# A change to a kernel

A Trainium2 kernel in Tile. Each change is traced through the code before it is run; then its result is given, and at the end why.

## The inputs

From the reference program:

~~~python
kernel_name = 'mk_adj_resnorm_d2_adj_512_c99611'
def setup_inputs(seed: int = 0):
    np.random.seed(seed)
    _w = jnp.asarray
    def _rec_inputs():
        import jax
        import jax.numpy as jnp
        _gk = jax.random.key(seed)
        x = -0.0002928 + 1 * jax.random.normal(jax.random.fold_in(_gk, 1), (128, 128, 512), jnp.float32)
        _a = jax.random.bernoulli(jax.random.fold_in(_gk, 2), 0.125, (128, 128, 128))
        adj = _a
        return x, adj
    x, adj = _rec_inputs()
    def _L0_gnn_setup():
        import jax, jax.numpy as jnp
        import numpy as np
        QUERY_DIM = 512
        HEADS = 4
        DIM_HEAD = 64
        INNER = HEADS * DIM_HEAD
        B, N = (4, 2048)
        key = jax.random.key(seed)
        ks = jax.random.split(key, 6)
        s = 1.0 / np.sqrt(QUERY_DIM)
        x = jax.random.normal(ks[0], (B, N, QUERY_DIM), dtype=jnp.float32)
        adjacency_mask = jax.random.randint(ks[1], (B, N, N), 0, 2) > 0
        Wq = jax.random.normal(ks[2], (QUERY_DIM, INNER), dtype=jnp.float32) * s
        Wk = jax.random.normal(ks[3], (QUERY_DIM, INNER), dtype=jnp.float32) * s
        Wv = jax.random.normal(ks[4], (QUERY_DIM, INNER), dtype=jnp.float32) * s
        Wo = jax.random.normal(ks[5], (INNER, QUERY_DIM), dtype=jnp.float32) * (1.0 / np.sqrt(INNER))
        bo = jnp.zeros((QUERY_DIM,), dtype=jnp.float32)
        return {'x': x, 'adjacency_mask': adjacency_mask, 'Wq': Wq, 'Wk': Wk, 'Wv': Wv, 'Wo': Wo, 'bo': bo}
    _L0_gnn_all = _L0_gnn_setup()
    _L0_gnn_in = {k: v for k, v in _L0_gnn_all.items() if k in ('Wq', 'Wk', 'Wv', 'Wo', 'bo', )}
    del _L0_gnn_all
    def _L1_gnn_setup():
        import jax, jax.numpy as jnp
        import numpy as np
        EMB = 512
        HEADS = 8
        HEAD_DIM = 64
        INNER = HEADS * HEAD_DIM
        B, S = (2, 2048)
        SCALE = HEAD_DIM ** (-0.5)
        MIN_SCORE = -1000000000.0
        LN_EPS = 1e-05
        key = jax.random.key(seed)
        ks = jax.random.split(key, 6)
        x = jax.random.normal(ks[0], (B, S, EMB), dtype=jnp.float32)
        graph_mask = jax.random.uniform(ks[1], (B, S, S)) < 0.05
        gamma = jnp.ones((EMB,), jnp.float32)
        beta = jnp.zeros((EMB,), jnp.float32)
        w_qkv = jax.random.normal(ks[2], (3 * INNER, EMB), jnp.float32) * EMB ** (-0.5)
        w_out = jax.random.normal(ks[3], (EMB, INNER), jnp.float32) * INNER ** (-0.5)
        b_out = jnp.zeros((EMB,), jnp.float32)
        return {'x': x, 'graph_mask': graph_mask, 'gamma': gamma, 'beta': beta, 'w_qkv': w_qkv, 'w_out': w_out, 'b_out': b_out}
    _L1_gnn_all = _L1_gnn_setup()
    _L1_gnn_in = {k: v for k, v in _L1_gnn_all.items() if k in ('gamma', 'beta', 'w_qkv', 'w_out', 'b_out', )}
    del _L1_gnn_all
    return {
        "x": x,
        "adj": adj,
        "L0_gnn_Wq": _L0_gnn_in["Wq"],
        "L0_gnn_Wk": _L0_gnn_in["Wk"],
        "L0_gnn_Wv": _L0_gnn_in["Wv"],
        "L0_gnn_Wo": _L0_gnn_in["Wo"],
        "L0_gnn_bo": _L0_gnn_in["bo"],
        "L1_gnn_gamma": _L1_gnn_in["gamma"],
        "L1_gnn_beta": _L1_gnn_in["beta"],
        "L1_gnn_w_qkv": _L1_gnn_in["w_qkv"],
        "L1_gnn_w_out": _L1_gnn_in["w_out"],
        "L1_gnn_b_out": _L1_gnn_in["b_out"],
    }
~~~

## The kernel

This version passes the check below.

~~~python
from contextlib import ExitStack
import numpy as np
import concourse.bass as bass
import concourse.tile as tile
from concourse import mybir
from concourse._compat import with_exitstack
from concourse.masks import make_identity
F32 = mybir.dt.float32
U8 = mybir.dt.uint8
AF = mybir.ActivationFunctionType
ALU = mybir.AluOpType
AX = mybir.AxisListType
PSUM = bass.MemoryType.PSUM
P = 128
D = 64
G = 2
EPS = 1e-5
NEG0 = -float(np.finfo(np.float32).max)
NEG1 = -1e9
SCALE = D ** -0.5
@with_exitstack
def kernel_body(ctx: ExitStack, tc: tile.TileContext, x, adj, wq, wk, wv, wo, bo,
                            gamma, beta, w_qkv, w_out, b_out, out):
    nc = tc.nc
    B, N, E = x.shape
    KC = E // P
    NG = B // G
    T = G * N
    INNER = (wq.shape[1], w_out.shape[1])
    HEADS = (INNER[0] // D, INNER[1] // D)
    const = ctx.enter_context(tc.tile_pool(name="const", bufs=1))
    one = ctx.enter_context(tc.tile_pool(name="one", bufs=1))
    two = ctx.enter_context(tc.tile_pool(name="two", bufs=2))
    three = ctx.enter_context(tc.tile_pool(name="three", bufs=3))
    six = ctx.enter_context(tc.tile_pool(name="six", bufs=6))
    dram = ctx.enter_context(tc.tile_pool(name="dram", bufs=2, space=bass.MemoryType.DRAM))
    ps_mm = ctx.enter_context(tc.tile_pool(name="ps_mm", bufs=4, space=PSUM))
    ps_st = ctx.enter_context(tc.tile_pool(name="ps_st", bufs=1, space=PSUM))
    ctx.enter_context(tc.manual_schedule())
    def mm_tile(name):
        return ps_mm.tile([P, 512], F32, tag="mm", name=name)
    later, latest = [], []
    def flush(what=later):
        while what:
            what.pop(0)()
    R, M = {}, {}
    spare = []
    def spare_rows(pool, tag, n):
        rows_n = pool.tile([P, n, E], F32, tag=tag, name=f"raw_{tag}_{len(spare)}")
        spare.extend(rows_n[:, i] for i in range(n))
    for i in range(4):
        spare_rows(six, "r", 2)
    for tag, n in (("qk1", 4), ("v1", 2), ("xT1", 2)):
        spare_rows(one, tag, n)
    def load(g):
        if g >= NG:
            return
        R[g] = six.tile([P, G, E], F32, tag="r", name=f"r_{g}")
        M[g] = six.tile([P, G, N], U8, tag="m", name=f"m_{g}")
        nc.sync.dma_start(R[g], x[g * G:(g + 1) * G].rearrange("b n e -> n b e"))
        nc.sync.dma_start(M[g], adj[g * G:(g + 1) * G].rearrange("b i j -> i b j"))
    R[0] = six.tile([P, G, E], F32, tag="r", name="r_0")
    M[0] = six.tile([P, G, N], U8, tag="m", name="m_0")
    for b in range(G):
        nc.sync.dma_start(R[0][:, b], x[b])
    ident = const.tile([P, P], F32, name="ident")
    make_identity(nc, ident)
    eye = const.tile([P, P], U8, name="eye")
    nc.vector.tensor_copy(eye, ident)
    mhalf = const.tile([P, 4], F32, name="mhalf")
    nc.gpsimd.memset(mhalf, -0.5)
    HF = INNER[0] // 2
    w0 = const.tile([P, KC, 2, 3, HF], F32, name="w0")
    ws0 = const.tile([P, 3, KC // 2, 3, HF], F32, name="ws0")
    for h in range(2):
        for i, w in enumerate((wq, wk, wv)):
            nc.sync.dma_start(w0[:, :, h, i, :], w[:, h * HF:(h + 1) * HF].rearrange("(c p) f -> p c f", p=P))
    nc.sync.dma_start(M[0], adj[:G].rearrange("b i j -> i b j"))
    load(1)
    wo0 = const.tile([P, INNER[0] // P, E], F32, name="wo0")
    nc.sync.dma_start(wo0, wo.rearrange("(c p) f -> p c f", p=P))
    bias0 = const.tile([P, E], F32, name="bias0")
    nc.sync.dma_start(bias0, bo[None, :].to_broadcast([P, E]))
    bias1 = const.tile([P, E], F32, name="bias1")
    w1 = const.tile([P, KC, 3 * INNER[1]], F32, name="w1")
    wo1 = const.tile([P, INNER[1] // P, E], F32, name="wo1")
    gb_raw = const.tile([2 * KC, P], F32, name="gb_raw")
    gb = const.tile([P, 2 * KC], F32, name="gb")
    setup = []
    def load_transposed(dst, src, name, scaled=0):
        rows, cols = src.shape
        raws = []
        for r in range(rows // P):
            raw = spare.pop(0)
            nc.sync.dma_start(raw, src[r * P:(r + 1) * P, :])
            raws.append(raw)
        def part(r):
            raw = raws[r]
            pt = mm_tile(f"{name}t_{r}")
            for c in range(cols // P):
                nc.tensor.transpose(pt[:, c * P:(c + 1) * P], raw[:, c * P:(c + 1) * P], ident)
            to = dst[:, :, r * P:(r + 1) * P]
            pt = pt.rearrange("p (c f) -> p c f", f=P)
            if r * P < scaled:
                nc.scalar.activation(to, pt, AF.Copy, scale=SCALE)
            elif r % 2:
                nc.scalar.copy(to, pt)
            else:
                nc.vector.tensor_copy(to, pt)
        setup.extend(lambda r=r: part(r) for r in range(rows // P))
    nc.sync.dma_start(gb_raw[:KC], gamma.rearrange("(c p) -> c p", p=P))
    nc.sync.dma_start(gb_raw[KC:], beta.rearrange("(c p) -> c p", p=P))
    def turn_gamma_beta():
        pt = mm_tile("gb_t")
        nc.tensor.transpose(pt[:, :2 * KC], gb_raw, ident[:2 * KC, :2 * KC])
        nc.vector.tensor_copy(gb, pt[:, :2 * KC])
    I1 = INNER[1]
    KH = KC // 2
    w1qk = w1[:, :, :2 * I1].rearrange("p c (t h f) -> p c t h f", t=2, h=2)
    w1v = w1[:, :, 2 * I1:].rearrange("p c (h f) -> p c h f", h=2)
    wsqk = const.tile([P, 3, KH, 2, I1 // 2], F32, name="wsqk")
    wsv = const.tile([P, 3, KH, I1 // 2], F32, name="wsv")
    def combine(eng, *sets):
        for n in range(4):
            for b11, b12, b21, b22, t2, t3, t4 in sets:
                o, a, b = ((b12, b12, b11), (t2, b22, b12), (t3, t2, b11), (t4, b21, t2))[n]
                eng.tensor_tensor(o, a, b, op=ALU.subtract)
    def weight_sums(w, ws):
        sets = []
        for c in range(KH):
            if w is w1qk:
                quarters = [w[:, d, :, h] for d in (c, KH + c) for h in range(2)]
            else:
                quarters = [w[:, d, h] for d in (c, KH + c) for h in range(2)]
            sets.append((*quarters, *(ws[:, i, c] for i in range(3))))
        combine(nc.vector, *sets)
    def weight_sums_0(eng, lo, hi):
        combine(eng, tuple(t.rearrange("p c t f -> p c (t f)") for t in (
            *(w0[:, c:c + KH, h, lo:hi] for c in (0, KH) for h in range(2)),
            *(ws0[:, i, :, lo:hi] for i in range(3)))))
    WSO = tuple(const.tile([P, 3, i // P // 2, E // 2], F32, name=f"wso{l}") for l, i in enumerate(INNER))
    def weight_sums_out(l):
        hk = INNER[l] // P // 2
        w = (wo0, wo1)[l]
        combine(nc.vector, (*(w[:, c:c + hk, h * E // 2:(h + 1) * E // 2] for c in (0, hk) for h in range(2)),
                            *(WSO[l][:, i] for i in range(3))))
    load_transposed(w1, w_qkv, "w_qkv", scaled=INNER[1])
    setup.append(turn_gamma_beta)
    load_transposed(wo1, w_out, "w_out")
    setup.append(setup.pop(-3))
    nc.sync.dma_start(bias1, b_out[None, :].to_broadcast([P, E]))
    WO = (wo0, wo1)
    RATIO, XT, QK, V, QKV = {}, {}, {}, {}, {}
    def put(t, name):
        scr = dram.tile(list(t.shape), F32, tag=name.split("_")[0], name=name)
        nc.sync.dma_start(scr, t)
        return scr
    def fetch(dst, scr):
        src = scr.rearrange("(a r) q x -> r q a x", r=32)
        for q in range(4):
            nc.sync.dma_start(dst[32 * q:32 * q + 32], src[:, q])
    SCR, RAW = {}, {}
    def turn(l, g):
        if not 0 <= g < NG:
            return
        t = one.tile([P, 4, G * KC * 32], F32, tag="turned", bufs=2, name=f"turned{l}_{g}")
        for b in range(G):
            nc.vector.transpose(t.rearrange("p a (b c i) -> p a b c i", b=G, c=KC)[:, :, b],
                                R[g][:, b].rearrange("p (c a i) -> p a c i", a=4, i=32))
        SCR[l] = put(t, f"scr{l}_{g}")
    def arrive(l, g):
        if not 0 <= g < NG:
            return
        RAW[l] = one.tile([P, 4, G, KC, 32], F32, tag="raw", name=f"raw{l}_{g}")
        fetch(RAW[l].rearrange("p a b c i -> p a (b c i)"), SCR[l])
    def transposed(g):
        xT = XT[0, g] = one.tile([P, KC, T], F32, tag="xT0", name=f"xT0_{g}")
        for b in range(G):
            pt = mm_tile(f"xt{g}_{b}")
            for c in range(KC):
                nc.tensor.transpose(pt[:, c * N:(c + 1) * N], R[g][:, b, c * P:(c + 1) * P], ident)
            (nc.scalar.copy, nc.vector.tensor_copy)[b](xT[:, :, b * N:(b + 1) * N],
                                                       pt.rearrange("p (c n) -> p c n", c=KC))
        if g > 0:
            sums(0, g)
    def in_order(g):
        if not 0 <= g < NG:
            return
        xT = XT[0, g] = one.tile([P, KC, T], F32, tag="xT0", name=f"xT0_{g}")
        for b in range(G):
            nc.scalar.copy(xT[:, :, b * N:(b + 1) * N].rearrange("p c (a j) -> p a c j", a=4),
                           RAW[0][:, :, b])
    def finish(g, half):
        if not 0 <= g < NG:
            return
        raw = RAW[1]
        if half == 0:
            XT[1, g] = one.tile([P, KC, T], F32, tag="xT1", name=f"xT1_{g}")
        xT = XT[1, g]
        for c in range(half * KH, (half + 1) * KH):
            nc.scalar.activation(xT[:, c, :].rearrange("p (b a j) -> p b a j", b=G, a=4),
                                 raw[:, :, :, c, :].rearrange("p a b j -> p b a j"),
                                 AF.Identity, bias=gb[:, KC + c:KC + c + 1], scale=gb[:, c:c + 1])
        if half == 1:
            sums(1, g)
    def finish_direct(g):
        xT = XT[1, g] = one.tile([P, KC, T], F32, tag="xT1", name=f"xT1_{g}")
        for b in range(G):
            pt = mm_tile(f"ht{g}_{b}")
            for c in range(KC):
                nc.tensor.transpose(pt[:, c * N:(c + 1) * N], R[g][:, b, c * P:(c + 1) * P], ident)
            for c in range(KC):
                o, i = xT[:, c, b * N:(b + 1) * N], pt[:, c * N:(c + 1) * N]
                scale, bias = gb[:, c:c + 1], gb[:, KC + c:KC + c + 1]
                if b == 0:
                    nc.scalar.activation(o, i, AF.Identity, bias=bias, scale=scale)
                else:
                    nc.vector.tensor_scalar(o, i, scale, bias, op0=ALU.mult, op1=ALU.add)
        sums(1, g)
    def sums(l, g):
        if not 0 <= g < NG:
            return
        xs = XS[l, g] = one.tile([P, 4, KH, N], F32, tag=f"xs{l}", name=f"xs{l}_{g}")
        halves_sums(xs, XT[l, g].rearrange("p (h c) (b n) -> p b h c n", h=2, b=2))
    def halves_sums(xs, a):
        s1, s2, s3, s4 = (xs[:, i] for i in range(4))
        for o, a0, a1, op in ((s1, a[:, 1, 0], a[:, 1, 1], ALU.add),
                              (s2, s1, a[:, 0, 0], ALU.subtract),
                              (s4, a[:, 0, 1], s2, ALU.subtract),
                              (s3, a[:, 0, 0], a[:, 1, 0], ALU.subtract)):
            nc.gpsimd.tensor_tensor(o, a0, a1, op=op)
    XS, ACC, EV = {}, {}, {}
    INTO = {1: ("a", True), 2: ("c", True), 6: ("a", False), 5: ("f", True), 7: ("a", False),
            4: ("a", False), 3: ("f", False)}
    def product(kind, g, i):
        if not 0 <= g < NG:
            return
        xT = XT[1, g].rearrange("p (h c) (b n) -> p b h c n", h=2, b=2)
        xs = XS[1, g]
        left = {1: xT[:, 0, 0], 2: xT[:, 0, 1], 3: xs[:, 3], 4: xT[:, 1, 1], 5: xs[:, 0],
                6: xs[:, 1], 7: xs[:, 2]}[i]
        w, ws = (w1qk, wsqk) if kind == "qk" else (w1v, wsv)
        def right(c):
            return {1: lambda: w[:, c, :, 0] if kind == "qk" else w[:, c, 0],
                    2: lambda: w[:, KH + c, :, 0] if kind == "qk" else w[:, KH + c, 0],
                    3: lambda: w[:, KH + c, :, 1] if kind == "qk" else w[:, KH + c, 1],
                    4: lambda: ws[:, 2, c], 5: lambda: w[:, c, :, 1] if kind == "qk" else w[:, c, 1],
                    6: lambda: ws[:, 0, c], 7: lambda: ws[:, 1, c]}[i]()
        which, first = INTO[i]
        if first and which == "c":
            ACC[kind, which] = mm_tile(f"{kind}{which}_{g}")
        elif first:
            ACC[kind, which] = ps_st.tile([P, 512], F32, tag=which, name=f"{kind}{which}_{g}")
        acc = ACC[kind, which]
        if kind == "qk":
            todo = [(acc[:, (t * 2 + j) * P:(t * 2 + j + 1) * P], right(c)[:, t, j * P:(j + 1) * P],
                     left[:, c], c) for t in range(2) for j in range(2) for c in range(KH)]
        else:
            todo = [(acc[:, :I1 // 2], left[:, c], right(c), c) for c in range(KH)]
        for n, (o, lhsT, rhs, c) in enumerate(todo):
            nc.tensor.matmul(o, lhsT, rhs, start=first and n == 0, stop=n == len(todo) - 1,
                             skip_group_check=True)
        taken(kind, g, i, acc)
    def taken(kind, g, i, acc):
        if i == 1:
            if kind == "qk":
                QK[1, g] = one.tile([P, 2 * I1 // P, T], F32, tag="qk1", name=f"qk1_{g}")
            else:
                V[1, g] = one.tile([P, G, I1], F32, tag="v1", name=f"v1_{g}")
        n = 512 if kind == "qk" else I1 // 2
        src = acc[:, :n]
        def whole(b, h):
            if kind == "qk":
                return QK[1, g].rearrange("p (t h j) n -> p t h j n", t=2, h=2)[:, :, h, :, b * N:(b + 1) * N]
            return V[1, g][:, b, h * n:(h + 1) * n]
        def like(ap, b, h):
            return ap.rearrange("p (t j n) -> p t j n", t=2, j=2) if kind == "qk" else ap
        if i in (1, 5, 6):
            e = one.tile([P, 512], F32, tag=f"e{i}", name=f"e{kind}{i}_{g}")[:, :n]
            EV[kind, i] = e
            nc.scalar.copy(e, src)
        elif i == 4:
            nc.scalar.copy(whole(1, 0), like(src, 1, 0))
        elif i in (2, 3, 7):
            b, h, e = {2: (0, 0, 1), 3: (0, 1, 6), 7: (1, 1, 5)}[i]
            nc.vector.tensor_add(whole(b, h), like(src, b, h), like(EV[kind, e], b, h))
    def product_0(g, *which):
        if not 0 <= g < NG:
            return
        xT = XT[0, g].rearrange("p (h c) (b n) -> p b h c n", h=2, b=2)
        xs = XS[0, g]
        for i in which:
            left = {1: xT[:, 0, 0], 2: xT[:, 0, 1], 3: xs[:, 3], 4: xT[:, 1, 1], 5: xs[:, 0],
                    6: xs[:, 1], 7: xs[:, 2]}[i]
            right = {1: w0[:, :KH, 0], 2: w0[:, KH:, 0], 3: w0[:, KH:, 1], 4: ws0[:, 2],
                     5: w0[:, :KH, 1], 6: ws0[:, 0], 7: ws0[:, 1]}[i]
            bank, first = INTO[i]
            if i == 1:
                QKV[g] = two.tile([P, G, 2, 3, P], F32, tag="qkv0", name=f"qkv0_{g}")
            if first and bank == "c":
                ACC[0, bank] = mm_tile(f"c0_{g}")
            elif first:
                ACC[0, bank] = ps_st.tile([P, 512], F32, tag=f"{bank}0", name=f"{bank}0_{g}")
            acc = ACC[0, bank]
            todo = [(t, c) for t in range(3) for c in range(KH)]
            for n, (t, c) in enumerate(todo):
                lhsT, rhs = (right[:, c, t], left[:, c]) if t < 2 else (left[:, c], right[:, c, t])
                nc.tensor.matmul(acc[:, t * P:(t + 1) * P], lhsT, rhs, start=first and n == 0,
                                 stop=n == len(todo) - 1, skip_group_check=True)
            src = acc[:, :3 * P]
            def whole(b, h):
                return QKV[g][:, b, h].rearrange("p t n -> p (t n)")
            if i in (1, 5, 6):
                EV[0, i] = one.tile([P, 512], F32, tag=f"e{i}", name=f"e0_{i}_{g}")[:, :3 * P]
                nc.scalar.copy(EV[0, i], src)
            elif i == 4:
                nc.scalar.copy(whole(1, 0), src)
            else:
                b, h, e = {2: (0, 0, 1), 3: (0, 1, 6), 7: (1, 1, 5)}[i]
                nc.vector.tensor_add(whole(b, h), src, EV[0, e])
    def plain_0(*what):
        xT = XT[0, 0]
        for kind, i in what:
            acc = mm_tile(f"plain_{kind}{i}")[:, :2 * P]
            for c in range(KC):
                lhsT, rhs = ((xT[:, c, i * N:(i + 1) * N], w0[:, c, :, 2]) if kind == 2 else
                             (w0[:, c, i, kind], xT[:, c]))
                nc.tensor.matmul(acc, lhsT, rhs, start=c == 0, stop=c == KC - 1)
            acc = acc.rearrange("p (x n) -> p x n", x=2)
            if kind == 0:
                nc.scalar.activation(QKV[0][:, :, i, 0], acc, AF.Copy, scale=SCALE)
            elif kind == 1:
                nc.vector.tensor_copy(QKV[0][:, :, i, 1], acc)
            else:
                nc.scalar.copy(QKV[0][:, i, :, 2], acc)
    def out_product(l, g, *which):
        if not 0 <= g < NG:
            return
        aT = AT[l, g]
        hk = INNER[l] // P // 2
        w, ws = WO[l], WSO[l]
        EH = E // 2
        for i in which:
            sums_at = {3: 3, 5: 0, 6: 1, 7: 2}
            left = (SO[l, g][:, sums_at[i]] if i in sums_at else
                    {1: aT[:, 0, :hk], 2: aT[:, 0, hk:], 4: aT[:, 1, hk:]}[i])
            right = {1: w[:, :hk, :EH], 2: w[:, hk:, :EH], 3: w[:, hk:, EH:], 4: ws[:, 2],
                     5: w[:, :hk, EH:], 6: ws[:, 0], 7: ws[:, 1]}[i]
            bank, first = INTO[i]
            if first and bank == "c":
                ACC["o", bank] = mm_tile(f"oc{l}_{g}")
            elif first:
                ACC["o", bank] = ps_st.tile([P, 512], F32, tag=(bank, f"{bank}0")[l == 1 or g >= NG - 2],
                                          name=f"o{bank}{l}_{g}")
            acc = ACC["o", bank][:, :EH]
            for c in range(hk):
                nc.tensor.matmul(acc, left[:, c], right[:, c], start=first and c == 0, stop=c == hk - 1,
                                 skip_group_check=True)
            b, h = {1: (0, 0), 2: (0, 0), 6: (0, 1), 3: (0, 1), 5: (1, 1), 7: (1, 1), 4: (1, 0)}[i]
            part = R[g][:, b, h * EH:(h + 1) * EH]
            nc.vector.tensor_add(part, acc, part)
    SM, TOTAL, NMAX, PT, AT, SO = {}, {}, {}, {}, {}, {}
    K0, K1 = HEADS[0] // 2, HEADS[1] // 2
    PARTS = (0, 1, 2)
    def group_of(s, part):
        g = s - (3 if part else 1)
        return g if 0 <= g < NG else None
    def scores(s):
        made = {}
        for part in PARTS:
            g = group_of(s, part)
            if g is None:
                continue
            if part == 1:
                ps = [ps_st.tile([P, 512], F32, tag=t, name=f"sc{part}_{g}_{t}") for t in ("a0", "f0")]
            else:
                ps = [mm_tile(f"sc{part}_{g}_{i}") for i in range(2)]
            ps = [x.rearrange("p (k n) -> p k n", n=N) for x in ps]
            if part == 0:
                for b in range(G):
                    for h in range(HEADS[0]):
                        r = slice((h % 2) * D, (h % 2 + 1) * D)
                        q_, k_ = (QKV[g][r, b, h // 2, i, :] for i in range(2))
                        nc.tensor.matmul(ps[h % 2][:, b * K0 + h // 2, :], q_, k_, start=True, stop=True)
            else:
                t = slice((part - 1) * N, part * N)
                for h in range(HEADS[1]):
                    r = slice((h % 2) * D, (h % 2 + 1) * D)
                    q_, k_ = (QK[1, g][r, i * K1 + h // 2, t] for i in range(2))
                    nc.tensor.matmul(ps[h % 2][:, h // 2, :], q_, k_, start=True, stop=True)
            made[part] = ps
        return made
    def with_self(g):
        if 0 <= g < NG:
            nc.vector.tensor_tensor(M[g], M[g], eye[:, None, :].to_broadcast([P, G, N]), op=ALU.max)
    def cleared(s, *parts):
        for part in parts:
            if group_of(s, part) is not None:
                sm = SM[part] = one.tile([P, 2, K1, N], F32, tag=f"sm{part}", name=f"sm{part}_{s}")
                nc.gpsimd.memset(sm, NEG1 if part else NEG0)
    def masked(made, s, *parts):
        for part in parts:
            g = group_of(s, part)
            if g is None:
                continue
            for i in range(2):
                if part == 0:
                    mask = M[g][:, :, None, :].to_broadcast([P, G, K0, N])
                    o, sc = (x.rearrange("p (b k) n -> p b k n", b=G) for x in (SM[0][:, i], made[0][i]))
                else:
                    mask = M[g][:, part - 1, None, :].to_broadcast([P, K1, N])
                    o, sc = SM[part][:, i], made[part][i]
                nc.vector.copy_predicated(o, mask, sc)
    def maxima(s, *parts):
        for part in parts:
            if group_of(s, part) is not None:
                NMAX[part] = one.tile([P, 2, K1], F32, tag=f"nmax{part}", name=f"nmax{part}_{s}")
                nc.vector.tensor_reduce(NMAX[part], SM[part], AX.X, ALU.max, negate=True)
                TOTAL[part] = one.tile([P, 2, K1], F32, tag=f"total{part}", name=f"total{part}_{s}")
    def exps(s, part, *halves):
        if group_of(s, part) is None:
            return
        sm, nmax, total = SM[part], NMAX[part], TOTAL[part]
        for i in halves:
            for k in range(K1):
                nc.scalar.activation(sm[:, i, k, :], sm[:, i, k, :], AF.Exp, bias=nmax[:, i, k:k + 1],
                                     accum_out=total[:, i, k:k + 1])
    def normalised(s, *parts):
        for part in parts:
            if group_of(s, part) is None:
                continue
            rec = one.tile([P, 2, K1], F32, tag=f"rec{part}", name=f"rec{part}_{s}")
            nc.vector.reciprocal(rec, TOTAL[part])
            nc.gpsimd.tensor_tensor(SM[part], SM[part], rec[:, :, :, None].to_broadcast([P, 2, K1, N]),
                                    op=ALU.mult)
    def turned_tile(s, part):
        pT = PT[group_of(s, part), part] = one.tile([P, 4, 2 * K1, 32], F32, tag=f"pT{part}",
                                                    name=f"pT{part}_{s}")
        return pT
    def blocks(s, *parts):
        for part in parts:
            if group_of(s, part) is not None:
                t = one.tile([P, 4, 2 * K1 * 32], F32, tag="turned", bufs=2, name=f"turnedp{part}_{s}")
                nc.vector.transpose(t.rearrange("p q (h r) -> p q h r", r=32),
                                    SM.pop(part).rearrange("p i k (q r) -> p q (i k) r", r=32))
                SCR["p", part] = put(t, f"scrp{part}_{s}")
    def probs_arrive(s, *parts):
        for part in parts:
            if group_of(s, part) is not None:
                fetch(turned_tile(s, part).rearrange("p a h i -> p a (h i)"), SCR.pop(("p", part)))
    def blocks_direct(s, *parts):
        for part in parts:
            if group_of(s, part) is None:
                continue
            sm, pT = SM.pop(part), turned_tile(s, part)
            for i in range(2):
                pt = mm_tile(f"pt{part}_{s}_{i}")
                for k in range(K1):
                    nc.tensor.transpose(pt[:, k * N:(k + 1) * N], sm[:, i, k, :], ident)
                (nc.scalar.copy, nc.vector.tensor_copy)[i](
                    pT[:, :, i * K1:(i + 1) * K1, :].rearrange("p a h r -> p h a r"),
                    pt.rearrange("p (h a r) -> p h a r", h=K1, a=4))
    def attend(s, *parts):
        for part in parts or PARTS:
            l = min(part, 1)
            g = s - (2, 4)[l]
            if not 0 <= g < NG:
                continue
            K = (K0, K1)[l]
            if part != 2:
                AT[l, g] = one.tile([P, G, K, N], F32, tag=f"aT{l}", name=f"aT{l}_{g}")
            pT = PT.pop((g, part))
            if part == 2:
                pm = mm_tile(f"av{part}_{g}")
            else:
                pm = ps_st.tile([P, 512], F32, tag="af"[part], name=f"av{part}_{g}")
            pm = pm.rearrange("p (k n) -> p k n", n=N)
            for b in range(G) if l == 0 else (part - 1,):
                for h in range(HEADS[l]):
                    i, kk = h % 2, h // 2
                    at = b * K0 + kk if l == 0 else kk
                    v = (QKV[g][:, b, kk, 2, i * D:(i + 1) * D] if l == 0
                         else V[1, g][:, b, h * D:(h + 1) * D])
                    nc.tensor.matmul(pm[i * D:(i + 1) * D, at, :].rearrange("p (a r) -> p a r", r=32), v,
                                     pT[:, :, i * K1 + at, :], start=True, stop=True)
            if l == 0:
                nc.scalar.copy(AT[l, g].rearrange("p b k n -> p (b k) n"), pm)
            else:
                nc.scalar.copy(AT[l, g][:, part - 1], pm)
    def out_sums(l, g):
        if not 0 <= g < NG:
            return
        K = HEADS[l] // 2
        so = SO[l, g] = one.tile([P, 4, K // 2, N], F32, tag=("so", "xs0")[l], name=f"so{l}_{g}")
        halves_sums(so, AT[l, g].rearrange("p b (h c) n -> p b h c n", h=2))
    def addend(l, g):
        if not 0 <= g < NG:
            return
        if l == 1:
            for b in range(G):
                nc.scalar.activation(R[g][:, b], R[g][:, b], AF.Copy, scale=RATIO[g][:, b:b + 1])
        nc.gpsimd.tensor_tensor(R[g], R[g], (bias0, bias1)[l][:, None, :].to_broadcast([P, G, E]),
                                op=ALU.add)
    MV = {}
    def stats(l, g, b):
        if not 0 <= g < NG:
            return
        if b == 0:
            MV[l, g] = two.tile([P, G, nc.vector.BN_AGGR_DIM], F32, tag="mv", name=f"mv{l}_{g}")
        st = three.tile([P, nc.vector.BN_STATS_DIM], F32, tag="st", name="st")
        nc.vector.bn_stats(st, R[g][:, b])
        nc.vector.bn_aggr(MV[l, g][:, b], st)
        if b == G - 1:
            roots(l, g)
    def power(l, g, var, n, plus, times=1.0):
        ve = two.tile([P, G], F32, tag=f"ve{n}", name=f"ve{l}{n}_{g}")
        nc.gpsimd.tensor_scalar(ve, var, times, plus, op0=ALU.mult, op1=ALU.add)
        root = two.tile([P, G], F32, tag=f"root{n}", name=f"root{l}{n}_{g}")
        nc.gpsimd.tensor_tensor(root, ve, mhalf[:, :G], op=ALU.pow)
        return ve, root
    def roots(l, g):
        mv = MV[l, g]
        if l == 0:
            ve1, root = power(l, g, mv[:, :, 1], 1, EPS * EPS, 1.0 + EPS)
        else:
            ve1, root = power(l, g, mv[:, :, 1], 1, EPS)
        shift = two.tile([P, G], F32, tag="shift", name=f"shift{l}_{g}")
        nc.gpsimd.tensor_tensor(shift, mv[:, :, 0], root, op=ALU.mult)
        nc.gpsimd.tensor_scalar_mul(shift, shift, -1.0)
        def ratios():
            ratio = RATIO[g] = three.tile([P, G], F32, tag="ratio", bufs=5, name=f"ratio_{g}")
            _, root0 = power(l, g, mv[:, :, 1], 0, EPS)
            nc.gpsimd.tensor_tensor(ratio, ve1, root, op=ALU.mult)
            nc.gpsimd.tensor_tensor(ratio, ratio, root0, op=ALU.mult)
        def norms():
            for b in range(G):
                nc.scalar.activation(R[g][:, b], R[g][:, b], AF.Identity, bias=shift[:, b:b + 1],
                                     scale=root[:, b:b + 1])
            if l == 1:
                nc.sync.dma_start(out[g * G:(g + 1) * G].rearrange("b n e -> n b e"), R[g])
        later.append(norms)
        if l == 0:
            latest.append(ratios)
    def whole_again():
        part = wo1[:, :K1 // 2, E // 2:]
        nc.vector.tensor_add(part, part, wo1[:, :K1 // 2, :E // 2])
    def out_plain(g, b, *steps):
        n = E // 2
        if 0 in steps:
            ACC["op", b] = ps_st.tile([P, 512], F32, tag=("a0", "f0")[b], name=f"op_{b}")
        acc = ACC["op", b]
        for i in steps:
            h = slice(i * n, (i + 1) * n)
            for c in range(K1):
                nc.tensor.matmul(acc[:, h], AT[1, g][:, b, c], wo1[:, c, h], start=i == 0 and c == 0,
                                 stop=c == K1 - 1, skip_group_check=True)
    def norm_plain(g, b):
        row = R[g][:, b]
        n = E // 2
        acc = ACC["op", b]
        st = two.tile([P, 2, nc.vector.BN_STATS_DIM], F32, tag="st_last", name=f"st_last{b}")
        for i in range(2):
            h = slice(i * n, (i + 1) * n)
            nc.vector.tensor_add(row[:, h], acc[:, h], row[:, h])
            nc.vector.bn_stats(st[:, i], row[:, h])
        mv = two.tile([P, nc.vector.BN_AGGR_DIM], F32, tag="mv", name=f"mv_last{b}")
        nc.vector.bn_aggr(mv, st)
        ve, root = (two.tile([P, 1], F32, tag=t, name=f"{t}_last{b}") for t in ("ve1", "root1"))
        nc.gpsimd.tensor_scalar(ve, mv[:, 1:2], 1.0, EPS, op0=ALU.mult, op1=ALU.add)
        nc.gpsimd.tensor_tensor(root, ve, mhalf[:, :1], op=ALU.pow)
        nc.vector.tensor_scalar(row, row, mv[:, 0:1], root, op0=ALU.subtract, op1=ALU.mult)
        nc.sync.dma_start(out[g * G + b], row)
    def v(g, *which):
        for i in which:
            product("v", g, i)
    def qk(g, *which):
        for i in which:
            product("qk", g, i)
    def prepare(n):
        for _ in range(min(n, len(setup))):
            setup.pop(0)()
    def opening():
        QKV[0] = two.tile([P, G, 2, 3, P], F32, tag="qkv0", name="qkv0_0")
        cleared(1, 0)
        transposed(0)
        plain_0((0, 0), (1, 0), (0, 1), (1, 1), (2, 0))
        for h in range(2):
            nc.scalar.activation(w0[:, :, h, 0, :], w0[:, :, h, 0, :], AF.Copy, scale=SCALE)
        weight_sums_0(nc.gpsimd, 0, 2)
        made = scores(1)
        plain_0((2, 1))
        masked(made, 1, 0)
        maxima(1, 0)
        transposed(1)
        weight_sums_0(nc.vector, 2, 3)
        exps(1, 0, 0)
        product_0(1, 1, 2)
        exps(1, 0, 1)
        prepare(2)
        load(2)
        normalised(1, 0)
        product_0(1, 6, 5)
        prepare(2)
        weight_sums_out(0)
        addend(0, 0)
        product_0(1, 7)
        blocks_direct(1, 0)
        cleared(2, 0)
        prepare(2)
        product_0(1, 3)
        prepare(4)
        product_0(1, 4)
        transposed(2)
    def step(s):
        direct = s in (2, 3)
        made = scores(s)
        load(s + 1)
        if s > 2:
            in_order(s)
            sums(0, s)
        masked(made, s, 0, 1, 2)
        attend(s)
        maxima(s, 0)
        if s > 3:
            maxima(s, 1)
        out_sums(0, s - 2)
        exps(s, 0, 0)
        product_0(s, 1)
        exps(s, 0, 1)
        out_product(0, s - 2, 1, 2, 5)
        if s == 3:
            maxima(s, 1)
        maxima(s, 2)
        product_0(s, 2)
        normalised(s, 0)
        out_product(0, s - 2, 6, 3)
        exps(s, 1, 0)
        stats(0, s - 2, 0)
        product_0(s, 6)
        exps(s, 1, 1)
        out_product(0, s - 2, 7)
        product_0(s, 5)
        out_product(0, s - 2, 4)
        stats(0, s - 2, 1)
        exps(s, 2, 0)
        product_0(s, 7)
        exps(s, 2, 1)
        normalised(s, 1)
        product_0(s, 3)
        blocks(s, 0)
        flush()
        product_0(s, 4)
        if direct:
            prepare(len(setup) - (s == 2))
        else:
            turn(1, s - 2)
        out_sums(1, s - 4)
        v(s - 3, 1, 2)
        out_product(1, s - 4, 1)
        if not direct:
            arrive(1, s - 2)
        blocks(s, 1)
        probs_arrive(s, 0)
        v(s - 3, 6, 5)
        out_product(1, s - 4, 2)
        normalised(s, 2)
        v(s - 3, 7, 3)
        turn(0, s + 1)
        v(s - 3, 4)
        flush(latest)
        cleared(s + 1, 0, 1)
        if direct:
            finish_direct(s - 2)
        else:
            finish(s - 2, 0)
        if s == 2:
            weight_sums(w1qk, wsqk)
            prepare(1)
        out_product(1, s - 4, 6, 5)
        if not direct:
            finish(s - 2, 1)
        out_product(1, s - 4, 7, 3, 4)
        blocks(s, 2)
        probs_arrive(s, 1)
        stats(1, s - 4, 0)
        stats(1, s - 4, 1)
        arrive(0, s + 1)
        probs_arrive(s, 2)
        cleared(s + 1, 2)
        addend(0, s - 1)
        with_self(s - 2)
        qk(s - 2, 1, 2, 6)
        flush()
        qk(s - 2, 5)
        addend(1, s - 3)
        qk(s - 2, 7, 3, 4)
        if s == 2:
            weight_sums(w1v, wsv)
        if s == 3:
            weight_sums_out(1)
    def closing(s):
        made = scores(s)
        masked(made, s, 0, 1, 2)
        attend(s)
        out_sums(0, s - 2)
        out_sums(1, s - 4)
        maxima(s, 0, 1)
        v(s - 3, 1, 2)
        exps(s, 0, 0)
        out_product(0, s - 2, 1)
        v(s - 3, 6)
        exps(s, 0, 1)
        out_product(0, s - 2, 2, 5)
        maxima(s, 2)
        v(s - 3, 5)
        exps(s, 1, 0)
        out_product(0, s - 2, 6, 3)
        normalised(s, 0)
        v(s - 3, 7)
        exps(s, 1, 1)
        out_product(0, s - 2, 7)
        stats(0, s - 2, 0)
        v(s - 3, 3)
        out_product(0, s - 2, 4)
        stats(0, s - 2, 1)
        v(s - 3, 4)
        out_product(1, s - 4, 1, 2)
        flush()
        exps(s, 2, 0)
        normalised(s, 1)
        blocks(s, 0)
        out_product(1, s - 4, 6, 5)
        finish_direct(s - 2)
        exps(s, 2, 1)
        flush(latest)
        out_product(1, s - 4, 7, 3, 4)
        blocks(s, 1)
        normalised(s, 2)
        probs_arrive(s, 0, 1)
        stats(1, s - 4, 0)
        stats(1, s - 4, 1)
        qk(s - 2, 1)
        cleared(s + 1, 0, 1)
        blocks(s, 2)
        probs_arrive(s, 2)
        cleared(s + 1, 2)
        addend(0, s - 1)
        addend(1, s - 3)
        with_self(s - 2)
        qk(s - 2, 2, 6)
        flush()
        qk(s - 2, 5, 7, 3, 4)
    def last():
        s = NG + 2
        made = scores(s)
        masked(made, s, 1)
        maxima(s, 1)
        attend(s)
        exps(s, 1, 0)
        masked(made, s, 2)
        maxima(s, 2)
        v(s - 3, 1)
        exps(s, 1, 1)
        out_product(1, s - 4, 1, 2)
        exps(s, 2, 0, 1)
        out_sums(1, s - 4)
        normalised(s, 1)
        v(s - 3, 2, 6)
        addend(1, s - 3)
        v(s - 3, 5)
        out_product(1, s - 4, 6, 5)
        whole_again()
        normalised(s, 2)
        v(s - 3, 7)
        blocks_direct(s, 1)
        v(s - 3, 3)
        out_product(1, s - 4, 7, 3)
        stats(1, s - 4, 0)
        out_product(1, s - 4, 4)
        v(s - 3, 4)
        attend(s + 1, 1)
        stats(1, s - 4, 1)
        blocks_direct(s, 2)
        flush()
        out_plain(NG - 1, 0, 0)
        attend(s + 1, 2)
        out_plain(NG - 1, 0, 1)
        norm_plain(NG - 1, 0)
        out_plain(NG - 1, 1, 0, 1)
        norm_plain(NG - 1, 1)
    opening()
    for s in range(2, NG):
        step(s)
    closing(NG)
    closing(NG + 1)
    last()
_INS = ['x', 'adj', 'L0_gnn_Wq', 'L0_gnn_Wk', 'L0_gnn_Wv', 'L0_gnn_Wo', 'L0_gnn_bo', 'L1_gnn_gamma',
        'L1_gnn_beta', 'L1_gnn_w_qkv', 'L1_gnn_w_out', 'L1_gnn_b_out']
_OUTS = [((128, 128, 512), 'float32')]
def kernel(**inputs):
    import numpy as _np
    import concourse.bacc as _bacc
    import concourse.tile as _tile
    from concourse import mybir as _mybir
    from concourse.bass_utils import run_bass_kernel_spmd as _run
    nc = _bacc.Bacc("TRN2", target_bir_lowering=False, num_devices=1)
    arrays, args = {}, []
    for name in _INS:
        a = _np.ascontiguousarray(inputs[name])
        arrays[f"in_{name}_dram"] = a
        args.append(nc.dram_tensor(f"in_{name}_dram", a.shape, _mybir.dt.from_np(a.dtype), kind="ExternalInput").ap())
    for i, (shape, dtype) in enumerate(_OUTS):
        dt = _mybir.dt.from_np(_np.dtype(dtype))
        args.append(nc.dram_tensor(f"out_{i}_dram", shape, dt, kind="ExternalOutput").ap())
    with _tile.TileContext(nc) as tc:
        kernel_body(tc, *args)
    r = _run(nc, [arrays], core_ids=[0])
    got = tuple(r.results[0][f"out_{i}_dram"] for i in range(len(_OUTS)))
    return got[0]
~~~

## The check

Each version is built for the chip and then run in the instruction-level simulator with its race detector on. The run must end, and the outputs must be finite and agree with the reference within bounds. A version can fail by a data race, a semaphore race, a deadlock, NaN or inf, wrong values, a read of memory that it has not written, or a refusal by the build. The simulator fills memory that was never written with NaN and refuses most reads of bytes that still belong to an earlier tile. Tile gives a tile its slot at its first write; tiles of one tag take their slots in the order in which the code first writes them, while other ready work may be reordered; a deadlock over slots is found when the kernel is built.

## Change 1, to the kernel above

~~~diff
--- before.py
+++ after.py
@@ -125,15 +125,15 @@
             for b11, b12, b21, b22, t2, t3, t4 in sets:
                 o, a, b = ((b12, b12, b11), (t2, b22, b12), (t3, t2, b11), (t4, b21, t2))[n]
                 eng.tensor_tensor(o, a, b, op=ALU.subtract)
-    def weight_sums(w, ws):
+    def weight_sums(eng, w, ws, *cs):
         sets = []
-        for c in range(KH):
+        for c in cs:
             if w is w1qk:
                 quarters = [w[:, d, :, h] for d in (c, KH + c) for h in range(2)]
             else:
                 quarters = [w[:, d, h] for d in (c, KH + c) for h in range(2)]
             sets.append((*quarters, *(ws[:, i, c] for i in range(3))))
-        combine(nc.vector, *sets)
+        combine(eng, *sets)
     def weight_sums_0(eng, lo, hi):
         combine(eng, tuple(t.rearrange("p c t f -> p c (t f)") for t in (
             *(w0[:, c:c + KH, h, lo:hi] for c in (0, KH) for h in range(2)),
@@ -203,7 +203,7 @@
                                  AF.Identity, bias=gb[:, KC + c:KC + c + 1], scale=gb[:, c:c + 1])
         if half == 1:
             sums(1, g)
-    def finish_direct(g):
+    def finish_direct(g, summed=True):
         xT = XT[1, g] = one.tile([P, KC, T], F32, tag="xT1", name=f"xT1_{g}")
         for b in range(G):
             pt = mm_tile(f"ht{g}_{b}")
@@ -216,7 +216,8 @@
                     nc.scalar.activation(o, i, AF.Identity, bias=bias, scale=scale)
                 else:
                     nc.vector.tensor_scalar(o, i, scale, bias, op0=ALU.mult, op1=ALU.add)
-        sums(1, g)
+        if summed:
+            sums(1, g)
     def sums(l, g):
         if not 0 <= g < NG:
             return
@@ -554,21 +555,28 @@
             for c in range(K1):
                 nc.tensor.matmul(acc[:, h], AT[1, g][:, b, c], wo1[:, c, h], start=i == 0 and c == 0,
                                  stop=c == K1 - 1, skip_group_check=True)
+    LAST = {}
+    def stats_plain(g, b, i):
+        row = R[g][:, b]
+        n = E // 2
+        h = slice(i * n, (i + 1) * n)
+        if i == 0:
+            LAST["st", b] = two.tile([P, 2, nc.vector.BN_STATS_DIM], F32, tag="st_last", name=f"st_last{b}")
+        st = LAST["st", b]
+        nc.vector.tensor_add(row[:, h], ACC["op", b][:, h], row[:, h])
+        nc.vector.bn_stats(st[:, i], row[:, h])
+        if i == 0:
+            return
+        mv = LAST["mv", b] = two.tile([P, nc.vector.BN_AGGR_DIM], F32, tag="mv", name=f"mv_last{b}")
+        nc.vector.bn_aggr(mv, st)
+        ve, root = (two.tile([P, 1], F32, tag=t, name=f"{t}_last{b}") for t in ("ve1", "root1"))
+        LAST["root", b] = root
+        nc.gpsimd.tensor_scalar(ve, mv[:, 1:2], 1.0, EPS, op0=ALU.mult, op1=ALU.add)
+        nc.gpsimd.tensor_tensor(root, ve, mhalf[:, :1], op=ALU.pow)
     def norm_plain(g, b):
         row = R[g][:, b]
-        n = E // 2
-        acc = ACC["op", b]
-        st = two.tile([P, 2, nc.vector.BN_STATS_DIM], F32, tag="st_last", name=f"st_last{b}")
-        for i in range(2):
-            h = slice(i * n, (i + 1) * n)
-            nc.vector.tensor_add(row[:, h], acc[:, h], row[:, h])
-            nc.vector.bn_stats(st[:, i], row[:, h])
-        mv = two.tile([P, nc.vector.BN_AGGR_DIM], F32, tag="mv", name=f"mv_last{b}")
-        nc.vector.bn_aggr(mv, st)
-        ve, root = (two.tile([P, 1], F32, tag=t, name=f"{t}_last{b}") for t in ("ve1", "root1"))
-        nc.gpsimd.tensor_scalar(ve, mv[:, 1:2], 1.0, EPS, op0=ALU.mult, op1=ALU.add)
-        nc.gpsimd.tensor_tensor(root, ve, mhalf[:, :1], op=ALU.pow)
-        nc.vector.tensor_scalar(row, row, mv[:, 0:1], root, op0=ALU.subtract, op1=ALU.mult)
+        nc.vector.tensor_scalar(row, row, LAST["mv", b][:, 0:1], LAST["root", b], op0=ALU.subtract,
+                                op1=ALU.mult)
         nc.sync.dma_start(out[g * G + b], row)
     def v(g, *which):
         for i in which:
@@ -607,6 +615,7 @@
         blocks_direct(1, 0)
         cleared(2, 0)
         prepare(2)
+        weight_sums(nc.gpsimd, w1qk, wsqk, 0)
         product_0(1, 3)
         prepare(4)
         product_0(1, 4)
@@ -627,11 +636,14 @@
         exps(s, 0, 0)
         product_0(s, 1)
         exps(s, 0, 1)
+        if s == 3:
+            product_0(s, 2)
         out_product(0, s - 2, 1, 2, 5)
         if s == 3:
             maxima(s, 1)
         maxima(s, 2)
-        product_0(s, 2)
+        if s != 3:
+            product_0(s, 2)
         normalised(s, 0)
         out_product(0, s - 2, 6, 3)
         exps(s, 1, 0)
@@ -674,7 +686,7 @@
         else:
             finish(s - 2, 0)
         if s == 2:
-            weight_sums(w1qk, wsqk)
+            weight_sums(nc.vector, w1qk, wsqk, 1)
             prepare(1)
         out_product(1, s - 4, 6, 5)
         if not direct:
@@ -695,7 +707,7 @@
         addend(1, s - 3)
         qk(s - 2, 7, 3, 4)
         if s == 2:
-            weight_sums(w1v, wsv)
+            weight_sums(nc.vector, w1v, wsv, 0, 1)
         if s == 3:
             weight_sums_out(1)
     def closing(s):
@@ -720,22 +732,23 @@
         exps(s, 1, 1)
         out_product(0, s - 2, 7)
         stats(0, s - 2, 0)
+        exps(s, 2, 0)
         v(s - 3, 3)
         out_product(0, s - 2, 4)
         stats(0, s - 2, 1)
         v(s - 3, 4)
         out_product(1, s - 4, 1, 2)
         flush()
-        exps(s, 2, 0)
+        exps(s, 2, 1)
         normalised(s, 1)
         blocks(s, 0)
         out_product(1, s - 4, 6, 5)
-        finish_direct(s - 2)
-        exps(s, 2, 1)
+        finish_direct(s - 2, False)
+        normalised(s, 2)
+        sums(1, s - 2)
         flush(latest)
         out_product(1, s - 4, 7, 3, 4)
         blocks(s, 1)
-        normalised(s, 2)
         probs_arrive(s, 0, 1)
         stats(1, s - 4, 0)
         stats(1, s - 4, 1)
@@ -762,10 +775,11 @@
         v(s - 3, 1)
         exps(s, 1, 1)
         out_product(1, s - 4, 1, 2)
-        exps(s, 2, 0, 1)
+        exps(s, 2, 0)
         out_sums(1, s - 4)
         normalised(s, 1)
         v(s - 3, 2, 6)
+        exps(s, 2, 1)
         addend(1, s - 3)
         v(s - 3, 5)
         out_product(1, s - 4, 6, 5)
@@ -785,8 +799,12 @@
         out_plain(NG - 1, 0, 0)
         attend(s + 1, 2)
         out_plain(NG - 1, 0, 1)
+        stats_plain(NG - 1, 0, 0)
+        stats_plain(NG - 1, 0, 1)
+        out_plain(NG - 1, 1, 0, 1)
+        stats_plain(NG - 1, 1, 0)
         norm_plain(NG - 1, 0)
-        out_plain(NG - 1, 1, 0, 1)
+        stats_plain(NG - 1, 1, 1)
         norm_plain(NG - 1, 1)
     opening()
     for s in range(2, NG):
~~~

### Trace

1. The diff, hunk by hunk.
 - `weight_sums(eng, w, ws, *cs)`: the engine and the chunk list become arguments. It touches `w1` and `wsqk`/`wsv`.
 - `finish_direct(g, summed=True)`: `sums(1, g)` becomes optional. Tag `xs1`.
 - `stats_plain` is split out of `norm_plain`. Tags `st_last`, `mv`, `ve1`, `root1`; PSUM `a0`/`f0`.
 - `opening`: new `weight_sums(nc.gpsimd, w1qk, wsqk, 0)` after the third `prepare(2)`.
 - `step`: for s = 3, `product_0(s, 2)` moves before `out_product(0, s - 2, 1, 2, 5)`. Tags `mm`, `e1`, `qkv0`.
 - `step`, s = 2: vector `weight_sums` on `w1qk` for chunk 1 only, and on `w1v` for chunks 0 and 1.
 - `closing`: both `exps(s, 2, ...)` and `normalised(s, 2)` move earlier, and `sums(1, s - 2)` is called on its own.
 - `last`: `exps(s, 2, 0, 1)` is split in two; the tail calls `stats_plain` and `norm_plain` interleaved.

2. Helper signature. Calls in the new text are `(nc.gpsimd, w1qk, wsqk, 0)`, `(nc.vector, w1qk, wsqk, 1)` and `(nc.vector, w1v, wsv, 0, 1)`. KH = KC // 2 = 2, so chunks 0 and 1 are each covered once for both weights. `w is w1qk` still holds, since the same object is passed. GpSimd reads and writes only SBUF here (`w1`, `wsqk`), so the operands are legal; the Trainium skill's PSUM page bars that engine from PSUM only. `combine` changes `b12` and `b11` in place, so a doubled chunk would be wrong; none is doubled.

3. Who writes the bytes that the new `opening` call reads? `w1` is `[P, 4, 1536]`, as I1 = 512. `load_transposed(w1, w_qkv, ...)` has rows = 1536, hence 12 parts. Part r writes `dst[:, :, r * P:(r + 1) * P]`, that is columns 128r to 128r+127 of all four chunks. These go into `setup` first, in order 0 to 11, then `turn_gamma_beta`, then the four `w_out` parts, with one of those moved to the end. The move `setup.append(setup.pop(-3))` takes a `w_out` part and does not disturb the first twelve.

4. Parts run before the new call, by hand.
 - `prepare(2)` after `exps(1, 0, 1)`: parts 0, 1, columns 0 to 255.
 - `prepare(2)` after `product_0(1, 6, 5)`: parts 2, 3, columns 256 to 511.
 - `prepare(2)` after `cleared(2, 0)`: parts 4, 5, columns 512 to 767.
 - Then `weight_sums(nc.gpsimd, w1qk, wsqk, 0)`.
 - Only afterwards `product_0(1, 3)` and `prepare(4)`: parts 6 to 9, columns 768 to 1279.
 Six parts stand written at the call.

5. What does the call read? `w1qk` is `w1[:, :, :1024]` viewed as `(t h f)` with t = 2, h = 2, f = 256. Columns for (t, h) are: (0,0) 0–255, (0,1) 256–511, (1,0) 512–767, (1,1) 768–1023. For c = 0 the quarters are `w[:, 0, :, 0]`, `w[:, 0, :, 1]`, `w[:, 2, :, 0]`, `w[:, 2, :, 1]`. Both h = 1 quarters span both t, so they include columns 768–1023 of chunks 0 and 2. Those belong to parts 6 and 7.

6. Does any other line write those columns earlier? `w1` comes from the `const` pool under its own name. No memset of it is printed, and the only other accesses are the transposed parts and the sums. `raws` are loaded early, but they are the source rows in `spare` tiles, not `w1`. The transposed evacuations alone fill `w1`. So nothing does.

7. The first instruction of `combine` for this set is `b12 = b12 - b11`, over both t. Its t = 1 half reads chunk 0, columns 768–1023, never written. The second, `t2 = b22 - t2`, reads chunk 2 of the same columns. Could dependency tracking put parts 6 and 7 in front? It follows the traced order: a read traced before a write gives write-after-read, so the later parts wait for this read. No reordering rescues it.

8. Downstream: `wsqk` chunk 0, t = 1 keeps whatever was made from the fill, NaN, and `qk` products 4, 6 and 7 use `ws` as K weights. Parts 6 and 7 then put plain weights over `b12`, losing the subtraction as well. The damage is not masked later, because step 2 redoes chunk 1 only.

9. `product_0(3, 2)` earlier: it takes an `mm` tile, reads `EV[0, 1]` from `product_0(s, 1)`, and ends in an add into `QKV[3]`, allocated at i = 1. The `out_product` for layer 0 uses tags `a` and `f` and its own key `("o", bank)`. Nothing is shared but the `mm` ring, whose tiles are evacuated within each call. Closed by `taken`-style evacuation `nc.vector.tensor_add(whole(b, h), src, EV[0, e])`.

10. `closing`: `maxima(s, 2)` stands before the moved `exps(s, 2, 0)`; `exps(s, 2, 1)` stands before `normalised(s, 2)`, and `blocks(s, 2)` comes after. `sums(1, s - 2)` follows `finish_direct`, which sets `XT[1, g]`, and precedes `qk(s - 2, 1)`. The earlier readers of `xs1` were the previous step's `qk`. In order.

11. `last`: `exps(s, 2, 1)` precedes `normalised(s, 2)`. In the tail, `LAST["mv", 0]` and `LAST["root", 0]` are written by `stats_plain(.., 0, 1)` before `norm_plain(.., 0)`. The second `mv`, `ve1`, `root1` take the other of two slots. `out_plain(NG - 1, 1, 0, 1)` completes in `f0` before `stats_plain(NG - 1, 1, 0)` reads it. Sound.

12. Weighing. One fault was found, and it is certain on every schedule: the GpSimd subtraction reads `w1` columns 768–1023 before parts 6 and 7 exist. The read of never-written memory is met first; NaN in the K projections of layer 1 would be its consequence if the run went on. The forecast is a failure by a read of unwritten memory, with NaN as the nearest other form.

Verdict before the run: it reads memory that it has not written, or goes out of bounds (chance of passing: 3 in 100).

### Result

The version read memory that it had not written, or went out of bounds.

~~~text
RuntimeError: Attempt to read data for sbuf tensor w1_118 (id: 25) accessed memory that's partially uninitialized
~~~

## Trying a fix

Steps 5 and 7 found this fault. The message's `w1_118` (id: 25) is the `w1` tile; "partially uninitialized" fits columns 768–1023, which parts 6 and 7 write. A repair must let `prepare(4)` run those parts before the GpSimd sums, still inside `opening`.

~~~diff
--- before.py
+++ after.py
@@ -616,7 +616,7 @@
         cleared(2, 0)
         prepare(2)
-        weight_sums(nc.gpsimd, w1qk, wsqk, 0)
         product_0(1, 3)
         prepare(4)
+        weight_sums(nc.gpsimd, w1qk, wsqk, 0)
         product_0(1, 4)
         transposed(2)
~~~

After `prepare(4)` ten parts are traced, so columns 0 to 1279 are written in all four chunks; the sums read only 0 to 1023. Tile then makes GpSimd wait for the evacuations. No tile or slot is added, and step 2 still sums chunk 1 before the first `qk`. The remaining risk is a second fault in the reordered `closing` or tail that the early stop hid; their orders recount as sound. Chance of passing: 93 in 100.

The patched version passed the check.

The pass confirms that the unwritten read is gone; the patched version was not run on a chip. The patch cures the fault and keeps the chunk 0 sums on GpSimd in `opening`. It gives up their place before `product_0(1, 3)` and parts 6 to 9. "A repair must let `prepare(4)` run those parts" is too strong: any `prepare` of those two parts ahead of the sums would do.

## Why change 1 failed

The rule comes from the check as stated: a version fails by a read of memory that it has not written. Tile tracks dependencies in the order of the code, so it cannot place a writer traced later in front of a read of the same bytes. Before the change, `prepare(4)` in `opening` had run parts 6 and 7 long before chunk 0 was summed in `step(2)`. A chip would be harmed too (not run): by the code, the t = 1 half of its chunk 0 sums would be built from leftover SBUF bytes.

The trace in hindsight. The forecast before the run was right, for the real cause. Steps 3 to 6 decided it: six parts written at the call, eight needed, and no other writer of `w1` before it.

Four steps contain false words. Step 2 says "`combine` changes `b12` and `b11` in place"; the outputs are `b12`, `t2`, `t3`, `t4`, so `b11` is only read. Step 7 gives the second instruction as "`t2 = b22 - t2`"; the tuple `(t2, b22, b12)` makes it `b22 - b12`. Step 6 says that the only other accesses to `w1` are the transposed parts and the sums; `product` also reads it through `w1qk` and `w1v`, though later and without writing it. Step 10 says that the earlier readers of `xs1` were the previous step's `qk`; the `v(s - 3, ...)` products of the same `closing` read `XS[1, s - 3]` too, and they all stand before the moved `sums(1, s - 2)`. None of these affects the finding.

The pass of the patched version settles, for the simulator only, the moved `product_0(s, 2)`, the `closing` order and the `stats_plain` tail, none of which the patch touches.

To carry over. When a call that reads a tile moves earlier among the deferred steps that fill the tile, count the steps already run and compare the bytes they have written with every byte that the call's views read.
